# A change to a kernel

A Trainium2 kernel in raw Bass. Each change is traced through the code before it is run; then its result is given, and at the end why.

## The inputs

From the reference program:

~~~python
kernel_name = 'mk_conv_preact_d4_conv_nhwc128_r2_9071e2'
~~~

The reference program's inputs, by name, type and shape:

~~~text
x: float32 [16, 48, 48, 64]
L0_conv_Wf: float32 [64, 132]
L0_conv_bf: float32 [132]
L0_conv_k0: float32 [3, 3, 1, 64]
L0_conv_k1: float32 [5, 5, 1, 64]
L0_conv_k2: float32 [7, 7, 1, 64]
L0_conv_Wh: float32 [64, 64]
L0_conv_bh: float32 [64]
L0_conv_gamma: float32 [64]
L0_conv_beta: float32 [64]
L0_conv_Wp: float32 [64, 64]
L0_conv_bp: float32 [64]
L1_conv_ln_w: float32 [64]
L1_conv_ln_b: float32 [64]
L1_conv_w1: float32 [512, 64]
L1_conv_w2: float32 [64, 256]
L2_conv_A_kernel: float32 [64, 7, 7]
L2_conv_B_kernel: float32 [64, 7, 7]
L2_conv_gate_A_kernel: float32 [64, 7, 7]
L2_conv_gate_B_kernel: float32 [64, 7, 7]
L2_conv_W_out: float32 [64, 64]
L2_conv_b_out: float32 [64]
L3_conv_kernel: float32 [3, 3, 64, 64]
L3_conv_bias: float32 [64]
L3_conv_offset_w: float32 [3, 3, 64, 18]
L3_conv_offset_b: float32 [18]
~~~

## The kernel

This version passes the check below. Parts that the changes do not touch are left out, as marked.

~~~python
import concourse.bass as bass
from concourse import mybir
from collections import namedtuple
from contextlib import ExitStack
FP32 = mybir.dt.float32
BF16 = mybir.dt.bfloat16
I32 = mybir.dt.int32
U32 = mybir.dt.uint32
ALU = mybir.AluOpType
ACT = mybir.ActivationFunctionType
AX = mybir.AxisListType
B, H, W, C = 16, 48, 48, 64
# ... lines 13 to 16 left out
J = HW // 128
# ... lines 18 to 28 left out
BR, BC_ = H // PR, W // PC
# ... lines 30 to 38 left out
NI = 4
# ... lines 40 to 56 left out
def upto(eng, sem, value):
    if not isinstance(value, int) or value > 0:
        eng.wait_ge(sem, value)
# ... lines 60 to 63 left out
def sems(nc, ctx, names):
    handles = [nc.alloc_semaphore(name=n) for n in names.split()]
    def give_back():
        nc.clear_and_free_semaphores(handles)
        nc.all_engine_barrier()
    ctx.callback(give_back)
    return namedtuple("Semaphores", names)(*handles)
class Tensors:
    def __init__(self, nc, ctx, ins, out):
        def sb(name, shape, dt=FP32):
            return ctx.enter_context(nc.sbuf_tensor(name, shape, dt))
# ... lines 75 to 96 left out
        self.wa = sb("wa", [128, 256], BF16)
        self.wb1 = sb("wb1", [128, 256], BF16)
        self.wb2 = sb("wb2", [128, 256], BF16)
# ... lines 100 to 112 left out
def phase_prep(nc, T):
    I = T.ins
    with ExitStack() as ctx:
        def sb(name, shape, dt=FP32):
            return ctx.enter_context(nc.sbuf_tensor(name, shape, dt))
        S = sems(nc, ctx, "p_load p_taps p_const p_dve p_pe p_zero p_pad p_toep p_iota")
# ... lines 119 to 148 left out
        ps = ctx.enter_context(nc.psum_tensor("ps", [128, 512], FP32))
# ... lines 150 to 239 left out
        def _(dve):
# ... lines 241 to 268 left out
            link(v.tensor_tensor(T.wp[0:C, :], T.wp[0:C, :], ps[0:C, 0:C], ALU.subtract))
            link(v.tensor_tensor(T.wp[C:C + 1, :], bprow[C:C + 1, :], ps[C:C + 1, 128:128 + C], ALU.add))
# ... lines 271 to 314 left out
            for t in range(2):
                v.tensor_copy(T.wa[:, 128 * t:128 * t + 128], psb[:, t, :])
                v.tensor_copy(T.wb1[:, 128 * t:128 * t + 128], psb[:, 2 + t, :])
                v.tensor_copy(T.wb2[:, 128 * t:128 * t + 128], psb[:, 4 + t, :])
# ... lines 319 to 321 left out
        def _(pe):
            pe.wait_ge(S.p_pe, 1)
            nc.tensor.matmul(ps[0:C, 0:C], cmean[:, :], T.wp[0:C, :], start=True, stop=True)
            nc.tensor.matmul(ps[0:C + 1, 128:128 + C], beta65[:, :], wpr[0:C, :], start=True, stop=True).then_inc(S.p_pe, 1)
# ... lines 326 to 339 left out
class GroupNorm:
    USES = 4 * NI
    def __init__(self, nc, ctx, T):
        def sb(name, shape):
            return ctx.enter_context(nc.sbuf_tensor("gn_" + name, shape, FP32))
        self.nc, self.T = nc, T
# ... lines 346 to 352 left out
        self.S = sems(nc, ctx, "gn_squared gn_reduced gn_summed gn_var gn_std")
# ... lines 354 to 357 left out
    def act_square(self, act, xs, sq, i):
        upto(act, self.S.gn_reduced, i)
# ... lines 360 to 363 left out
    def pe_sum(self, pe, ps, np_, i):
        pe.wait_ge(self.S.gn_reduced, i + 1)
        ones = self.T.onesp if np_ == PP else self.T.onesg
        return self.nc.tensor.matmul(ps[0:np_, :], ones[0:np_, 0:np_], self.red[0:np_, :], start=True, stop=True).then_inc(self.S.gn_summed, 1)
    def pe_sum_wide(self, pe, ps, i):
        pe.wait_ge(self.S.gn_reduced, i + 1)
        return self.nc.tensor.matmul(ps, self.T.onesp[:, :], self.red[0:PP, :], start=True, stop=True).then_inc(self.S.gn_summed, 1)
# ... lines 371 to 375 left out
    def dve_var(self, dve, link, ps, np_, i):
# ... lines 377 to 379 left out
        link(v.tensor_reduce(ms, ps[0:np_, :].rearrange("p (g t) -> p g t", t=2), AX.X, ALU.add))
# ... lines 381 to 394 left out
    def rows(self, ap, np_, tiles):
        return bc(ap[0:np_, :], [np_, tiles, C], 1)
def pair_dma(nc, eng, tile, dram, n, sem, load):
    for h, part in enumerate(halves(tile)):
        side = dram[bass.ds(n, 1), h, :, :, :].rearrange("a w r c -> (a w) r c")
        with nc.allow_non_contiguous_dma(reason="256-byte rows"):
            eng.dma_start(part, side).then_inc(sem, 16) if load else eng.dma_start(side, part).then_inc(sem, 16)
def bank(t, np_, shape):
    n = 1
    for k in shape:
        n *= k
    names = " ".join("abc"[:len(shape)])
    sizes = dict(zip("abc", shape))
    return t[0:np_, 0:n].rearrange(f"p ({names}) -> p {names}", **sizes)
def conv_mms(nc, ps, lhs_of, rhs_of, reach):
    for k, off in enumerate(range(-reach, reach + 1)):
        last = nc.tensor.matmul(ps, lhs_of(off), rhs_of(off), start=(k == 0), stop=(off == reach))
    return last
class Stages:
    COUNT = 6
    def __init__(self, nc, ctx):
        self.sem = sems(nc, ctx, "stage").stage
    def enter(self, eng, G, i):
        upto(eng, self.sem, 4 * (G * self.COUNT + i))
    def leave(self, eng):
        eng.sem_inc(self.sem, 1)
class StageA:
    STEPS = [12, 4, 4] + [12, 8, 7] * (NI - 1) + [8, 6, 6] + [1, 1, 1]
    def __init__(self, nc, ctx, tmp, T, st, gn, pb):
        def sb(name, shape, dt=FP32):
            return tmp.enter_context(nc.sbuf_tensor("a_" + name, shape, dt))
        self.nc, self.T, self.st, self.gn = nc, T, st, gn
        self.S = sems(nc, ctx, "a_x_in0 a_x_in1 a_used a_xn a_xt_full a_xt_free a_q_full a_c_full a_q_free a_c_free a_q_out0 a_q_out1")
# ... lines 428 to 433 left out
        self.pst = [bank(pb[k], C + 1, (4, PP)) for k in range(2)]
        self.psq = bank(pb[2], PP, (6, C + 4))
        self.psc = bank(pb[3], PP, (8, C))
        self.psn = pb[4][:, 0:2 * C]
# ... lines 438 to 440 left out
        nc, T, S = self.nc, self.T, self.S
# ... lines 442 to 465 left out
    def act(self, act, G, k, between):
        nc, T, S, gn = self.nc, self.T, self.S, self.gn
# ... lines 468 to 477 left out
        if 1 <= k <= NI and p == 0:
            for g in range(6):
                act.wait_ge(S.a_xt_full, 24 * G + 6 * m + g + 1)
                ps = self.pst[g % 2]
                nc.scalar.activation(self.xt[:, 4 * g:4 * g + 4, :], ps, ACT.Copy)
                for h in (0, PITCH):
                    dst = apv(self.xm[:, :, :], 4 * g * PP + h + W - 1, [list(self.xm[:, :, :].ap[0]), [PP, 4], [-1, W]])
                    last = nc.scalar.activation(dst, ps[:, :, h:h + W], ACT.Copy)
# ... lines 486 to 505 left out
    def pe(self, pe, G, k):
        nc, T, S, gn = self.nc, self.T, self.S, self.gn
# ... lines 508 to 511 left out
        if 1 <= k <= NI and p == 0:
            pe.wait_ge(S.a_xn, NI * G + m + 1)
            for g in range(6):
                upto(pe, S.a_xt_free, 24 * G + 6 * m + g - 1)
# ... lines 516 to 520 left out
        if 1 <= k <= NI and p:
            for g in (0, 1) if p == 1 else (2, 3):
                pe.wait_ge(S.a_xt_free, 24 * G + 6 * m + -(-(6 * g + 6) // 4))
                upto(pe, S.a_q_free, 16 * G + 4 * m + g)
# ... lines 525 to 527 left out
                if g < 3:
                    pe.wait_ge(S.a_xt_free, 24 * G + 6 * m + 2 * g + 2)
                    upto(pe, S.a_c_free, 12 * G + 3 * m + g)
# ... lines 531 to 536 left out
    def dve(self, dve, link, G, k):
        nc, T, S, gn, v = self.nc, self.T, self.S, self.gn, self.nc.vector
# ... lines 539 to 557 left out
        if k < NI and p == 2:
            gn.dve_scale(dve, link, PP, i)
            xu = self.xn[:, k % 2, :, 0:C]
            v.tensor_tensor(xu, self.xs[:, k % 2, :, :], gn.rows(gn.a, PP, NR), ALU.mult).then_inc(S.a_used, 1)
            dve.wait_ge(S.a_used, NI * G + k + 1)
            v.tensor_tensor(xu, xu, gn.rows(gn.d, PP, NR), ALU.add).then_inc(S.a_xn, 1)
# ... lines 564 to 566 left out
class StageB:
    STEPS = [8] * 19
    def __init__(self, nc, ctx, tmp, T, st, pb):
        def sb(name, shape, dt=FP32):
            return tmp.enter_context(nc.sbuf_tensor("b_" + name, shape, dt))
        self.nc, self.T, self.st = nc, T, st
        self.S = sems(nc, ctx, "b_t00 b_t01 b_t10 b_t11 b_t20 b_t21 b_gap b_halo b_c0 b_c1 b_c2 b_g0 b_g1 b_g2 b_mir b_acc b_mean b_ctx b_gt")
        S = self.S
# ... lines 575 to 582 left out
        self.ps = [bank(pb[l], PP, (16, NR)) for l in range(3)]
        self.psm = [bank(pb[3 + k], PP, (16, NR)) for k in range(2)]
        self.psg = bank(pb[0], C, (NI,))
    def sp(self, sp, G, k):
        nc, T, S = self.nc, self.T, self.S
        def load(l, q):
            for hi in range(2):
                src = bass.AP(T.zl0.tensor, T.zl0.offset + ORG + PITCH * (1 - hi) - (W - 1) + BASE0[l] * PITCH + 4 * q * ZL0,
                              [[1, W], [ZL0, 4], [1, LB[l]]])
                dst = halves(self.tt[:, q % 2, OB[l]:OB[l] + 4 * LB[l]])[hi].rearrange("p (c t) -> p c t", c=4)
# ... lines 593 to 607 left out
    def pe(self, pe, G, k):
        nc, T, S = self.nc, self.T, self.S
        mid = slice(R0, R0 + NR)
# ... lines 611 to 615 left out
        for l in range(3):
# ... lines 617 to 622 left out
            upto(pe, self.done[l], 16 * G + q)
            for c in range(4):
# ... lines 625 to 632 left out
                last = conv_mms(nc, self.ps[l][:, NI * c:NI * c + NI, :], lhs, rhs, RD0[l])
            last.then_inc(self.full[l], 1)
        q = k - 2
        if 0 <= q < 16:
            upto(pe, S.b_acc, 16 * G + q - 1)
# ... lines 638 to 645 left out
    def act(self, act, G, k, between):
        nc, T, S = self.nc, self.T, self.S
        mid = slice(R0, R0 + NR)
        if k == 0:
            self.st.enter(act, G, 1)
        for l in range(3):
# ... lines 652 to 655 left out
            if l == 0:
                upto(act, S.b_acc, 16 * G + q - 3)
                dst = self.b1[:, q % 4, :, mid]
            elif l == 1:
                upto(act, S.b_mir, 16 * G + q - 2)
                dst = self.b2[:, q % 3, :, mid]
            else:
                upto(act, S.b_acc, 16 * G + q - 1)
                dst = self.b3[:, q % 2, :, :]
            nc.scalar.activation(dst, self.ps[l], ACT.Gelu).then_inc(self.done[l], 1)
# ... lines 666 to 671 left out
    def dve(self, dve, link, G, k):
        nc, T, S, v = self.nc, self.T, self.S, self.nc.vector
        mid = slice(R0, R0 + NR)
# ... lines 675 to 681 left out
        if 0 <= q < 16:
# ... lines 683 to 686 left out
            gate = [bc(T.R[:, C + 1 + l, :, mid], four, 1) for l in range(3)]
# ... lines 688 to 690 left out
            link(v.tensor_tensor(rc, x1, gate[0], ALU.mult))
            dve.wait_ge(S.b_mir, 16 * G + q + 1)
            link(v.tensor_tensor(self.tmp[:, :, :, :], pm, gate[1], ALU.mult))
            link(v.tensor_tensor(rc, rc, self.tmp[:, :, :, :], ALU.add))
            link(v.tensor_tensor(self.tmp[:, :, :, :], x3, gate[2], ALU.mult))
# ... lines 696 to 700 left out
class StageC:
    STEPS = [2, 8, 8, 4] + [8, 9, 12, 8] * (NI - 1) + [8, 1, 7, 6] + [6, 2, 1, 1]
    def __init__(self, nc, ctx, tmp, T, st, gn, pb):
        def sb(name, shape, dt=FP32):
            return tmp.enter_context(nc.sbuf_tensor("c_" + name, shape, dt))
        self.nc, self.T, self.st, self.gn = nc, T, st, gn
        self.S = sems(nc, ctx, "c_x_in0 c_x_in1 c_q_in0 c_q_in1 c_t_full c_t_free c_gw c_gwr c_m_full c_m_free c_xo c_sq c_var c_std c_aug c_x1 c_out0 c_out1")
# ... lines 708 to 717 left out
        self.pst = [bank(pb[k], C + 2, (4, PP)) for k in range(2)]
        self.psm = [bank(pb[2 + k], PP, (8, C)) for k in range(2)]
        self.psw = pb[4]
        self.psn = pb[4][:, 2 * C:4 * C]
# ... lines 722 to 729 left out
        nc, T, S = self.nc, self.T, self.S
# ... lines 731 to 761 left out
    def pe(self, pe, G, k):
        nc, T, S, gn = self.nc, self.T, self.S, self.gn
# ... lines 764 to 769 left out
        if 1 <= k <= NI and p == 0:
            pe.wait_ge(S.c_aug, NI * G + m + 1)
            for g in range(6):
                upto(pe, S.c_t_free, 48 * G + t2 + g - 1)
# ... lines 774 to 778 left out
        if k < NI and p == 1:
            upto(pe, S.c_gwr, NI * G + k)
# ... lines 781 to 783 left out
            for g in range(6):
                upto(pe, S.c_t_free, 48 * G + t1 + g - 1)
# ... lines 786 to 788 left out
        if 1 <= k <= NI and p == 2:
            for g in range(3):
                pe.wait_ge(S.c_t_free, 48 * G + t2 + 2 * g + 2)
                upto(pe, S.c_m_free, 24 * G + m2 + g - 1)
# ... lines 793 to 795 left out
        if k < NI and p == 2:
            pe.wait_ge(S.c_gwr, NI * G + k + 1)
            for g in range(3):
                pe.wait_ge(S.c_t_free, 48 * G + t1 + 2 * g + 2)
                upto(pe, S.c_m_free, 24 * G + m1 + g - 1)
# ... lines 801 to 807 left out
        nc, T, S, gn = self.nc, self.T, self.S, self.gn
# ... lines 809 to 817 left out
                nc.scalar.activation(self.xt[:, 4 * g:4 * g + 4, :], self.pst[g % 2][0:C + 1, :, :], ACT.Copy).then_inc(S.c_t_free, 1)
                if g == 0:
                    between()
        u, t1 = k % 2, self.turns(k, False, 6)
        if k < NI and p == 1:
            act.wait_ge(S.c_gw, NI * G + k + 1)
            nc.scalar.activation(T.wh[C:C + 1, u, :], self.psw[C:C + 1, 0:C], ACT.Copy).then_inc(S.c_gwr, 1)
            between()
            for g in range(6):
                act.wait_ge(S.c_t_full, 48 * G + t1 + g + 1)
                nc.scalar.activation(self.ct[:, 4 * g:4 * g + 4, :], self.pst[g % 2], ACT.Copy).then_inc(S.c_t_free, 1)
        if k < NI and p == 2:
            act.wait_ge(S.c_xo, NI * G + k + 1)
            nc.scalar.activation(self.sq[:, :, :], self.xo[:, u, :, 0:C], ACT.Square).then_inc(S.c_sq, 1)
        if k < NI and p == 3:
            act.wait_ge(S.c_var, NI * G + k + 1)
            nc.scalar.activation(self.rs[:, u, :], self.s2[:, u, :], ACT.Sqrt).then_inc(S.c_std, 1)
        if 1 <= k <= NI and p == 3:
            act.wait_ge(S.c_x1, NI * G + k)
            gn.act_square(act, self.xs[:, (k - 1) % 2, :, :], self.sq[:, :, :], gn.use(G, 1, k - 1))
        if k >= 2 and p == 0:
            gn.act_std(act, 128, gn.use(G, 1, k - 2))
        if k == NI + 1 and p == 3:
            act.wait_ge(S.c_t_free, 48 * (G + 1))
            self.st.leave(act)
    def dve(self, dve, link, G, k):
        nc, T, S, gn, v = self.nc, self.T, self.S, self.gn, self.nc.vector
        x_in, q_in = (S.c_x_in0, S.c_x_in1), (S.c_q_in0, S.c_q_in1)
        k, p = divmod(k, 4)
        if k == 0 and p == 0:
            self.st.enter(dve, G, 2)
        if 1 <= k <= NI and p == 2:
            m, m2 = k - 1, self.turns(k, True, 3)
            u = m % 2
            dve.wait_ge(x_in[u], 80 * G + 16 + 32 * (m // 2 + 1))
            if m:
                dve.wait_ge(gn.S.gn_reduced, gn.use(G, 1, m - 1) + 1)
            for g in range(3):
                dve.wait_ge(S.c_m_full, 24 * G + m2 + g + 1)
                v.tensor_tensor(self.sq[:, 8 * g:8 * g + 8, :], self.psm[(m2 + g) % 2],
                                bc(self.rs[:, u, 8 * g:8 * g + 8], [PP, 8, C], 2), ALU.mult).then_inc(S.c_m_free, 1)
            dve.wait_ge(S.c_m_free, 24 * G + m2 + 3)
            v.tensor_tensor(self.xs[:, u, :, :], self.xs[:, u, :, :], self.sq[:, :, :], ALU.add).then_inc(S.c_x1, 1)
            dve.wait_ge(S.c_x1, NI * G + m + 1)
        u, m1 = k % 2, self.turns(k, False, 3)
        s1, s2 = self.s1[:, :], self.s2[:, u, :]
        if k < NI and p == 2:
            dve.wait_ge(q_in[u], 80 * G + 16 + 32 * (k // 2 + 1))
            for g in range(3):
                dve.wait_ge(S.c_m_full, 24 * G + m1 + g + 1)
                v.tensor_tensor(self.xo[:, u, 8 * g:8 * g + 8, 0:C], self.qs[:, u, 8 * g:8 * g + 8, :], self.psm[(m1 + g) % 2], ALU.mult)\
                    .then_inc(S.c_m_free, 1)
            dve.wait_ge(S.c_m_free, 24 * G + m1 + 3)
            dve.sem_inc(S.c_xo, 1)
            link(v.tensor_reduce(s1, self.xo[:, u, :, 0:C], AX.X, ALU.add))
            link(v.tensor_scalar(s1, s1, 1.0 / C, None, ALU.mult))
            link(v.tensor_tensor(s1, s1, s1, ALU.mult))
            dve.wait_ge(S.c_sq, NI * G + k + 1)
            link(v.tensor_reduce(s2, self.sq[:, :, :], AX.X, ALU.add))
            link(v.scalar_tensor_tensor(s2, s2, 1.0 / C, s1, ALU.mult, ALU.subtract))
            v.tensor_scalar(s2, s2, 0.0, 1e-3, ALU.max, ALU.add).then_inc(S.c_var, 1)
        if k < NI and p == 3:
            dve.wait_ge(S.c_std, NI * G + k + 1)
            polished(nc, link, self.rs[:, u, :], self.rt[:, :], s2)
            v.tensor_tensor(self.xo[:, u, :, C], s2, self.rs[:, u, :], ALU.mult).then_inc(S.c_aug, 1)
        if 1 <= k <= NI and p == 3:
            gn.dve_sums(dve, PP, self.xs[:, (k - 1) % 2, :, :], self.sq[:, :, :], gn.use(G, 1, k - 1))
        if k >= 2 and p == 0:
            gn.dve_var(dve, link, self.psn, 128, gn.use(G, 1, k - 2))
        if k >= 2 and p == 1:
            gn.dve_scale(dve, link, 128, gn.use(G, 1, k - 2), T.norm1[:, k - 2, :, :])
        if k == NI + 1 and p == 3:
            self.st.leave(dve)
class StageL:
    HEAD = 2
    PER = 7
    STEPS = [14, 16] + [14, 7, 10, 10, 10, 9, 8] * (NI - 1) + [14, 8, 6, 10, 10, 8, 12] + [1]
    F = 4 * C
    def __init__(self, nc, ctx, tmp, T, st, gn, pb):
        def sb(name, shape, dt=FP32):
# ... lines 898 to 904 stand in the diff
        self.xn = sb("xn", [128, J, C])
# ... lines 906 to 912 stand in the diff
        self.gt = sb("gt", [128, J, 2, 128], BF16)
        self.ot = sb("ot", [128, J, C])
        self.s1, self.s2, self.rs, self.bs, self.sx2, self.am, self.fs, self.hm = \
            [sb(n, [128, J]) for n in ("s1", "s2", "rs", "bs", "sx2", "am", "fs", "hm")]
# ... lines 917 to 923 stand in the diff
    def loaded(self, eng, G, m):
        eng.wait_ge(self.lin[m % 3], 16 * (NI // 3 * (m // 3) + 1) + 16 * (2 if m % 3 == 0 else 1) * G)
    def sp(self, sp, G, k):
        nc, T, S = self.nc, self.T, self.S
        out = (S.l_out0, S.l_out1)
        def load(m):
            with nc.allow_non_contiguous_dma(reason="256-byte rows"):
                sp.dma_start(self.xs[:, m % 3, :, :], self.sd[bass.ds(G * NI + m, 1), :, :, :].rearrange("a p j c -> (a p) j c")).then_inc(self.lin[m % 3], 16)
        if k == 0:
            self.st.enter(sp, G, 3)
            for m in range(3):
                load(m)
        m, p = divmod(k - self.HEAD, self.PER)
        if k >= self.HEAD + self.PER and p == 2 or m == NI:
            m -= 1
            sp.wait_ge(S.l_x2, NI * G + m + 1)
            with nc.allow_non_contiguous_dma(reason="256-byte rows"):
                sp.dma_start(self.od[bass.ds(G * NI + m, 1), :, :, :].rearrange("a p j c -> (a p) j c"), self.xs[:, m % 3, :, :]).then_inc(out[m % 2], 16)
            if m + 3 < NI:
                sp.wait_ge(out[m % 2], 32 * G + 16)
                load(m + 3)
        if k == len(self.STEPS) - 1:
            for u in range(2):
                sp.wait_ge(out[u], 32 * (G + 1))
            self.st.leave(sp)
    def pe(self, pe, G, k):
        nc, T, S, gn = self.nc, self.T, self.S, self.gn
        NT = J // 6 + J // 3
        def h_transposes(m):
            pe.wait_ge(S.l_hq, NI * G + m + 1)
            for q in range(J // 6):
                i = m * NT + q
                upto(pe, S.l_tr_free, NI * NT * G + i - 1)
                for t in range(6):
                    last = nc.tensor.transpose(self.ptr[i % 2][:, t, :], self.hq[:, 6 * q + t, :, :].rearrange("p a c -> p (a c)"), T.identb[:, :])
                last.then_inc(S.l_tr_full, 1)
        def g_transposes(m, q):
            i = m * NT + J // 6 + q
            upto(pe, S.l_tr_free, NI * NT * G + i - 1)
            for t in range(6):
                last = nc.tensor.transpose(self.ptr[i % 2][:, t, :], self.gq[:, 3 * q + t // 2, 128 * (t % 2):128 * (t % 2) + 128], T.identb[:, :])
            last.then_inc(S.l_tr_full, 1)
        def products(m, q):
            pe.wait_ge(S.l_tr_free, NI * NT * G + m * NT + J // 6 + 2 * q + 2)
            upto(pe, S.l_o_free, 3 * NI * G + 3 * m + q)
            for t in range(6):
                for i in range(6):
                    last = nc.tensor.matmul(self.pso[:, t, :], self.gt[:, 6 * q + t, i % 2, :], T.w2q[:, i // 2, i % 2, :],
                                            start=(i == 0), stop=(i == 5))
            last.then_inc(S.l_o_full, 1)
        if k == 0:
            self.st.enter(pe, G, 3)
        if k == self.HEAD - 1:
            h_transposes(0)
        m, p = divmod(k - self.HEAD, self.PER)
        if k < self.HEAD or m == NI:
            return
        ahead = m < NI - 1
# ... lines 982 to 995 stand in the diff
            pe.wait_ge(S.l_gq, 2 * NI * G + 2 * m + 1)
            for q in range(3):
                g_transposes(m, q)
            products(m, 0)
        if p == 5:
            pe.wait_ge(S.l_gq, 2 * NI * G + 2 * m + 2)
            for q in range(3, 6):
                g_transposes(m, q)
            products(m, 1)
        if p == 6 and ahead:
            h_transposes(m + 1)
        if p == 6 and not ahead:
            products(m, 2)
        if p == 6 and not ahead:
            pe.wait_ge(S.l_o_full, 3 * NI * (G + 1))
            self.st.leave(pe)
    def act(self, act, G, k, between):
        nc, T, S, gn = self.nc, self.T, self.S, self.gn
        NT = J // 6 + J // 3
        def square_h(m):
            act.wait_ge(S.l_xn, NI * G + m + 1)
            nc.scalar.activation(self.ex[:, :, :], self.xn[:, :, :], ACT.Square).then_inc(S.l_sqh, 1)
        def std_h(m):
            act.wait_ge(S.l_var, NI * G + m + 1)
            nc.scalar.activation(self.rs[:, :], self.s2[:, :], ACT.Sqrt).then_inc(S.l_std, 1)
        def layer_norm(m):
            act.wait_ge(S.l_rstd, NI * G + m + 1)
            for j in range(J):
                last = nc.scalar.activation(self.xn[:, j, :], self.xn[:, j, :], ACT.Identity, scale=self.rs[:, j:j + 1], bias=self.bs[:, j:j + 1])
            last.then_inc(S.l_ln, 1)
        def h_out(m):
            for q in range(J // 6):
                i = m * NT + q
                act.wait_ge(S.l_tr_full, NI * NT * G + i + 1)
                nc.scalar.activation(self.ht[:, 6 * q:6 * q + 6, :], self.ptr[i % 2], ACT.Copy).then_inc(S.l_tr_free, 1)
        def g_out(m, q):
            i = m * NT + J // 6 + q
            act.wait_ge(S.l_tr_full, NI * NT * G + i + 1)
            dst = self.gt[:, 3 * q:3 * q + 3, :, :].rearrange("p j a t -> p (j a) t")
            nc.scalar.activation(dst, self.ptr[i % 2], ACT.Copy).then_inc(S.l_tr_free, 1)
        def g_scaled(m, half):
            if half == 0:
                act.wait_ge(S.l_fs, NI * G + m + 1)
            for j in range(J // 2 * half, J // 2 * (half + 1)):
                last = nc.scalar.activation(self.g[:, j, :], self.g[:, j, :], ACT.Copy, scale=self.fs[:, j:j + 1])
            last.then_inc(S.l_gs, 1)
        if k == 0:
            self.st.enter(act, G, 3)
            between()
            square_h(0)
            std_h(0)
        if k == 1:
            layer_norm(0)
            h_out(0)
            between()
        m, p = divmod(k - self.HEAD, self.PER)
        if m == NI:
            between()
        if k < self.HEAD or m == NI:
            return
        ahead = m < NI - 1
# ... lines 1057 to 1067 stand in the diff
        if p == 2:
            g_scaled(m, 0)
            if ahead:
                square_h(m + 1)
            g_scaled(m, 1)
            between()
            if ahead:
                std_h(m + 1)
        if p == 3 and ahead:
            layer_norm(m + 1)
        if p == 4:
            upto(act, S.l_o_full, 3 * (NI * G + m))
            for q in range(3):
                g_out(m, q)
                if q == 0:
                    between()
        if p == 5:
            for q in range(3, 6):
                g_out(m, q)
                if q == 3:
                    between()
        if p == 6 and ahead:
            h_out(m + 1)
            between()
        if p == 6 and not ahead:
            act.wait_ge(S.l_tr_free, NI * NT * (G + 1))
            self.st.leave(act)
    def dve(self, dve, link, G, k):
        nc, T, S, gn, v = self.nc, self.T, self.S, self.gn, self.nc.vector
        shape = [128, J, C]
        xn = self.xn[:, :, :]
        def quantise(val, e, out, done):
            link(v.tensor_scalar(e.bitcast(I32), val.bitcast(I32), 0x7F800000, None, ALU.bitwise_and))
            link(v.tensor_scalar(e, e, 2.0 ** -6, 1.5 * 2.0 ** 20, ALU.max, ALU.mult))
            link(v.tensor_tensor(val, val, e, ALU.add))
            last = v.tensor_tensor(out, val, e, ALU.subtract)
            last.then_inc(done, 1) if done is not None else link(last)
        def normalise(m):
            self.loaded(dve, G, m)
            link(v.tensor_tensor(xn, self.xs[:, m % 3, :, :], gn.rows(T.norm1[:, m, 0, :], 128, J), ALU.mult))
            v.tensor_tensor(xn, xn, gn.rows(T.norm1[:, m, 1, :], 128, J), ALU.add).then_inc(S.l_xn, 1)
            dve.wait_ge(S.l_xn, NI * G + m + 1)
            link(v.tensor_reduce(self.s1[:, :], xn, AX.X, ALU.add))
            link(v.tensor_scalar(self.s1[:, :], self.s1[:, :], -1.0 / C, None, ALU.mult))
            link(v.tensor_tensor(self.hm[:, :], self.s1[:, :], self.s1[:, :], ALU.mult))
            dve.wait_ge(S.l_sqh, NI * G + m + 1)
            link(v.tensor_reduce(self.s2[:, :], self.ex[:, :, :], AX.X, ALU.add))
            link(v.scalar_tensor_tensor(self.s2[:, :], self.s2[:, :], 1.0 / C, self.hm[:, :], ALU.mult, ALU.subtract))
            v.tensor_scalar(self.s2[:, :], self.s2[:, :], 0.0, 1e-5, ALU.max, ALU.add).then_inc(S.l_var, 1)
        def rstd_h(m):
            dve.wait_ge(S.l_std, NI * G + m + 1)
            polished(nc, link, self.rs[:, :], self.hm[:, :], self.s2[:, :])
            v.tensor_tensor(self.bs[:, :], self.s1[:, :], self.rs[:, :], ALU.mult).then_inc(S.l_rstd, 1)
        def h_scaled(m):
            dve.wait_ge(S.l_ln, NI * G + m + 1)
            link(v.tensor_tensor(xn, xn, bc(T.lnw[:, :], shape, 1), ALU.mult))
            link(v.tensor_tensor(xn, xn, bc(T.lnb[:, :], shape, 1), ALU.add))
            link(v.tensor_reduce(self.hm[:, :], xn, AX.X, ALU.max, apply_absolute_value=True))
            link(v.tensor_scalar(self.hm[:, :], self.hm[:, :], 1e-12, 1.0 / FP8_MAX, ALU.max, ALU.mult))
            link(v.reciprocal(self.s2[:, :], self.hm[:, :]))
            link(v.tensor_tensor(xn, xn, bc(self.s2[:, :], shape, 2), ALU.mult))
        def h_quantised(m):
            link(v.tensor_tensor(self.sx2[:, :], self.hm[:, :], self.hm[:, :], ALU.mult))
            quantise(xn, self.ex[:, :, :], self.hq[:, :, 0, :], None)
# ... lines 1132 to 1141 stand in the diff
            link(v.tensor_tensor(am, am, self.sx2[:, :], ALU.mult))
            link(v.tensor_scalar(so, am, 1e-12, 1.0 / FP8_MAX, ALU.max, ALU.mult))
            link(v.reciprocal(fs, so))
            v.tensor_tensor(fs, fs, self.sx2[:, :], ALU.mult).then_inc(S.l_fs, 1)
        def g_quantised(m, half):
            part = slice(J // 2 * half, J // 2 * (half + 1))
            dve.wait_ge(S.l_gs, 2 * NI * G + 2 * m + half + 1)
            quantise(self.g[:, part, :], self.eg[:, :, :], self.gq[:, part, :], S.l_gq)
            dve.wait_ge(S.l_gq, 2 * NI * G + 2 * m + half + 1)
        def result(m, q):
            dve.wait_ge(S.l_o_full, 3 * NI * G + 3 * m + q + 1)
            v.tensor_tensor(self.ot[:, 6 * q:6 * q + 6, :], self.pso, bc(self.so[:, m % 2, 6 * q:6 * q + 6], [128, 6, C], 2), ALU.mult).then_inc(S.l_o_free, 1)
            if q < 2:
                return
            dve.wait_ge(S.l_o_free, 3 * NI * G + 3 * (m + 1))
            xs = self.xs[:, m % 3, :, :]
            v.tensor_tensor(xs, xs, self.ot[:, :, :], ALU.add).then_inc(S.l_x2, 1)
            dve.wait_ge(S.l_x2, NI * G + m + 1)
        if k == 0:
            self.st.enter(dve, G, 3)
            normalise(0)
        if k == 1:
            rstd_h(0)
            h_scaled(0)
            h_quantised(0)
        m, p = divmod(k - self.HEAD, self.PER)
        if k < self.HEAD or m == NI:
            return
        ahead = m < NI - 1
        if p == 0:
            g_of(m)
        if p == 1:
            g_scale(m)
            if m:
                result(m - 1, 2)
        if p == 2 and ahead:
            normalise(m + 1)
        if p == 3:
            g_quantised(m, 0)
            if ahead:
                rstd_h(m + 1)
        if p == 4:
            g_quantised(m, 1)
        if p == 5:
            result(m, 0)
            if ahead:
                h_scaled(m + 1)
        if p == 6:
            if ahead:
                h_quantised(m + 1)
            result(m, 1)
        if p == 6 and not ahead:
            result(m, 2)
        if p == 6 and not ahead:
            self.st.leave(dve)
class StageD:
    @staticmethod
    def steps(n):
        return [14, 0, 0, 0] + [38, 0, 0, 0] + [9, 9, 9, 10] * n + [12, 0, 0, 0]
    def __init__(self, nc, ctx, tmp, T, st, gn, pb):
        def sb(name, shape, dt=FP32):
            return tmp.enter_context(nc.sbuf_tensor("d_" + name, shape, dt))
        self.nc, self.T, self.st, self.gn = nc, T, st, gn
        self.S = sems(nc, ctx, "n_in0 n_in1 n_done n_out d_wd0 d_wd1 d_x0 d_x1 d_conv d_c d_e d_bt d_ga d_gc d_abs d_exp d_sp d_h d_at d_e2 d_zz")
        S = self.S
        self.x_in, self.p_in = (S.n_in0, S.n_in1), (S.d_x0, S.d_x1)
        self.px = sb("px", [KP, 2, BR, BC_, C])
        self.wd = sb("wd", [KP, C, 3, WIN])
        self.gas = sb("gas", [WIN, C, 4])
        xs1 = sb("xs1", [NH, NR + 6, C])
        xs0 = sb("xs0", [NH, NR + 6, C])
        self.xs = [t[:, :, :] for t in (xs0, xs1)]
        self.xo = sb("xo", [NH, HC, 4, C])
        self.c1 = self.px[0:C, 0, 0, 0:6, :].rearrange("p b c -> p (b c)")
        self.sq, self.eg = T.spare, T.gate
        self.ab = T.spare.rearrange("p j c -> p (j c)").rearrange("p (c k) -> p c k", c=C)
        self.psx = [t.rearrange("p (c k) -> p c k", k=64) for t in (pb[0][0:NPAT, :], pb[1][0:NPAT, :])]
        self.pga = pb[2][0:WIN, 0:256].rearrange("p (c k) -> p c k", k=4)
        self.pgt = pb[2][0:C, 256:256 + 4 * WIN].rearrange("p (a b k) -> p a b k", a=2, b=2)
        self.psn = pb[4][:, 6 * C:8 * C]
    def sp(self, sp, P, k):
        nc, T, S = self.nc, self.T, self.S
# ... lines 1224 to 1232 left out
        def store(m):
# ... lines 1234 to 1236 left out
            rows = [((ym - 3) % 4, 4, BR, ym, (ym + 1) // 4, 0) for ym in range(4)]
            rows += [(H - 3, 1, 3, 0, 0, 1), (0, 1, 1, 3, 12, 1), (1, 1, 2, 0, 13, 1)]
            for y, dy, n, ym, yd, across in rows:
# ... lines 1240 to 1278 left out
    def pe(self, pe, P, k):
        nc, T, S, gn = self.nc, self.T, self.S, self.gn
# ... lines 1281 to 1283 left out
        def conv(c):
            if m == 0 and c % 4 == 0:
                pe.wait_ge((S.d_wd0, S.d_wd1)[c // 4], 16 * (P.turn + 1))
            upto(pe, S.d_bt, 8 * (P.base + m) + c - 1)
# ... lines 1288 to 1304 left out
        if 0 <= m < P.n and p == 3:
            if n >= 2:
                pe.wait_ge(S.d_gc, P.base + P.turn + n - 1)
            for ch in range(C):
                rhs = self.px[:, m % 2, 0:BR:BR - 1, 0:BC_:BC_ - 1, ch]
                last = nc.tensor.matmul(self.pga[:, ch, :].rearrange("p (a b) -> p a b", a=2), self.wd[:, ch, 2, :], rhs, start=True, stop=True)
# ... lines 1311 to 1325 left out
    def act(self, act, P, k, between):
        nc, T, S, gn = self.nc, self.T, self.S, self.gn
# ... lines 1328 to 1334 left out
        def gate(c):
            turn = 8 * (P.base + m) + c
            act.wait_ge(S.d_c, turn + 1)
            upto(act, S.d_bt, turn - 1)
# ... lines 1339 to 1347 left out
        if 0 <= m < P.n:
            gate(2 * p)
            between()
            gate(2 * p + 1)
# ... lines 1352 to 1355 left out
        if n >= 1 and p == (0 if m == P.n else 3):
# ... lines 1357 to 1363 left out
            if m < P.n:
                last = nc.scalar.activation(self.gas[:, :, :], self.pga, ACT.Copy)
            last.then_inc(S.d_gc, 1)
        if 0 <= m < P.n and p == 3:
            ab, i = self.ab, P.base + m
            upto(act, S.d_h, i)
# ... lines 1370 to 1383 left out
    def dve(self, dve, link, P, k):
        nc, T, S, gn, v = self.nc, self.T, self.S, self.gn, self.nc.vector
# ... lines 1386 to 1391 left out
        def normalise():
            i = gn.of(P, 0, k)
            gn.dve_scale(dve, link, NH, i)
            link(v.tensor_tensor(xs, xs, gn.rows(gn.a, NH, NR + 6), ALU.mult))
            upto(dve, S.n_out, 224 * (P.base + k))
# ... lines 1397 to 1439 left out
        T, S, v = self.T, self.S, self.nc.vector
# ... lines 1441 to 1445 left out
class StageF:
# ... lines 1447 to 1449 left out
    def __init__(self, nc, ctx, tmp, T, st, gn, pb):
        def sb(name, shape, dt=FP32):
            return tmp.enter_context(nc.sbuf_tensor("f_" + name, shape, dt))
        self.nc, self.T, self.st, self.gn = nc, T, st, gn
        self.S = sems(nc, ctx, "f_in0 f_in1 f_pad f_one f_ta_full f_ta_free f_zz f_m_full f_m_free f_y_full f_y_free f_x3 f_xn f_dup f_off f_o_free "
                               "f_idx f_cw f_x3_out f_edge f_table f_i_out")
        S = self.S
# ... lines 1457 to 1460 left out
        self.ht = sb("ht", [C + 2, HW])
# ... lines 1462 to 1471 left out
        self.pth = [pb[k][0:C, 0:3 * NPAT].rearrange("p (i a b) -> p i a b", i=3, a=BR) for k in range(2)]
        self.pta = [bank(pb[k], 128, (4, NH)) for k in range(2)]
        self.pm = bank(pb[2], NH, (8, C))
        self.py = bank(pb[3], 128, (J // 2, 54))
        self.po = bank(pb[4], 128, (J, KK, 2))
        self.psn = pb[4][:, J * KK * 2:J * KK * 2 + 2 * C]
# ... lines 1478 to 1490 left out
    def sp(self, sp, P, k):
        nc, T, S = self.nc, self.T, self.S
# ... lines 1493 to 1497 left out
        def table(m):
            xn = self.xn[:, :, 0, :]
            row = list(xn.ap[0])
            for dy in range(2):
                for dx in range(2):
                    for h in range(2):
                        dst = self.tab[P.base + m][1 - dy:1 - dy + H, 1 - dx + NR * h:1 - dx + NR * h + NR, (2 * dy + dx) * C:(2 * dy + dx + 1) * C]
                        src = apv(xn, h * row[0], [[2 * row[0], H], [2 * C, NR], [1, C]])
                        with nc.allow_non_contiguous_dma(reason="256-byte rows"):
# ... lines 1507 to 1545 left out
    def pe(self, pe, P, k):
        nc, T, S, gn = self.nc, self.T, self.S, self.gn
# ... lines 1548 to 1550 left out
        def h_turn(g):
            upto(pe, S.f_ta_free, 14 * P.base + self.turn_h(a) + g - 1)
# ... lines 1553 to 1555 left out
        def x_turn(g):
# ... lines 1557 to 1559 left out
            upto(pe, S.f_ta_free, 14 * P.base + self.turn_x(P, b) + g - 1)
# ... lines 1561 to 1563 left out
        def out_turn(g):
            if g == 0:
                pe.wait_ge(S.f_zz, P.base + a + 1)
            upto(pe, S.f_m_free, 3 * (P.base + a) + g)
            hv = self.ht[:, :].rearrange("c (p j) -> c j p", j=NR)
# ... lines 1569 to 1571 left out
        def taps(half, n0, n1):
            if n0 == 0:
                if half == 0:
                    pe.wait_ge(S.f_ta_free, 14 * P.base + self.turn_x(P, c) + 6)
                upto(pe, S.f_y_free, 2 * (P.base + c) + half)
# ... lines 1577 to 1583 left out
        def combine():
            pe.wait_ge(S.f_y_free, 2 * (P.base + c) + 2)
            upto(pe, S.f_o_free, P.base + c)
# ... lines 1587 to 1632 left out
    def act(self, act, P, k, between):
        nc, T, S, gn = self.nc, self.T, self.S, self.gn
        j, p = divmod(k, 3)
        a, b, c = j, j - 1, j - 2
        def taps(half):
            act.wait_ge(S.f_y_full, 2 * (P.base + c) + half + 1)
            upto(act, S.f_off, P.base + c)
# ... lines 1640 to 1668 left out
        if p == 0:
            if new:
                if a:
                    act.wait_ge(S.f_m_full, 3 * (P.base + a))
                for g in range(8):
                    act.wait_ge(S.f_ta_full, 14 * P.base + self.turn_h(a) + g + 1)
                    base = (PR - 1 - g // 2) * W + PC - 1 - 3 * (g % 2)
                    hd = self.ht[0:C, :]
# ... lines 1677 to 1713 left out
    def dve(self, dve, link, P, k):
        nc, T, S, gn, v = self.nc, self.T, self.S, self.gn, self.nc.vector
        j, p = divmod(k, 3)
        xs = self.xs[:, j % 2, :, :]
        if k == 0:
            self.st.enter(dve, P.G, P.stage + 1)
            v.memset(self.ht[C:C + 2, :], 1.0).then_inc(S.f_one, 1)
        if p == 0 and j < P.n:
            dve.wait_ge(S.f_ta_free, 14 * P.base + self.turn_h(j) + 8)
            hd, zz = self.ht[0:C, :], T.zz[:, 96 * (P.first + j):96 * (P.first + j) + 96].rearrange("c (a r b w) -> c a r b w", a=2, r=PR, b=2)
# ... lines 1724 to 1735 left out
        if p == 2 and j < P.n:
# ... lines 1737 to 1739 left out
            upto(dve, S.f_table, 128 * (P.base + j))
# ... lines 1741 to 1743 left out
            link(v.tensor_tensor(xn, xs, gn.rows(gn.a, NH, NR), ALU.mult))
            v.tensor_tensor(xn, xn, gn.rows(gn.d, NH, NR), ALU.add).then_inc(S.f_xn, 1)
# ... lines 1746 to 1750 left out
    def places(self, dve, link, P, m):
        nc, T, S, v = self.nc, self.T, self.S, self.nc.vector
        MAGIC = 1.5 * 2.0 ** 23
        dve.wait_ge(S.f_off, P.base + m + 1)
        upto(dve, S.f_i_out, 32 * (P.base + m))
# ... lines 1756 to 1773 left out
class Deform:
# ... lines 1775 to 1777 left out
    def __init__(self, nc, ctx, T, pv, pw, pc):
        def sb(name, shape, dt=FP32):
            return ctx.enter_context(nc.sbuf_tensor("e_" + name, shape, dt))
        self.nc, self.T = nc, T
        self.S = sems(nc, ctx, "e_i_in0 e_i_in1 e_xr_in0 e_xr_in1 e_cw e_g0a e_g0b e_g1a e_g1b e_vw e_add e_v_full e_v_free e_o_full e_res e_out e_one")
        S = self.S
# ... lines 1784 to 1792 left out
        self.psv = bank(pv, 128, (4, 128))
        self.psw = pw[0:C, 0:128]
        self.pso = pw[:, 128:512].rearrange("p (b c) -> p b c", b=6)
        self.cwp = bank(pc, 128, (J // 2, KK, 4))
# ... lines 1797 to 1800 left out
    def load(self, sp, i, F, tables, places):
        nc, T, S, f = self.nc, self.T, self.S, F.S
# ... lines 1803 to 1814 left out
        with nc.allow_non_contiguous_dma(reason="256-byte rows"):
            sp.dma_start(self.xr[:, u, :, :], self.x3t[i]).then_inc(self.xr_in[u], 16)
    def store(self, sp, i):
        nc, S = self.nc, self.S
        sp.wait_ge(S.e_res, 3 * (i + 1) + 1)
        with nc.allow_non_contiguous_dma(reason="256-byte rows"):
            sp.dma_start(self.outd[i], self.xr[:, i % 2, :, :]).then_inc(S.e_out, 16)
    def pool(self, pool, t):
        nc, T, S = self.nc, self.T, self.S
# ... lines 1824 to 1837 left out
        nc, T, S = self.nc, self.T, self.S
# ... lines 1839 to 1844 left out
        last = nc.tensor.matmul(o, self.vt5[:, :], T.wk5[:, :], start=False, stop=True)
# ... lines 1846 to 1848 left out
        nc, T, S = self.nc, self.T, self.S
# ... lines 1850 to 1861 left out
        nc, S = self.nc, self.S
# ... lines 1863 to 1869 left out
        nc, S, v = self.nc, self.S, self.nc.vector
# ... lines 1871 to 1891 left out
        S, v = self.S, self.nc.vector
# ... lines 1893 to 1903 left out
    for G, group in enumerate(sizes):
# ... lines 1905 to 1913 left out
    for G, group in enumerate(PARTS):
# ... lines 1915 to 1936 left out
    order, clock, due, tiles, ready, loaded, tables, stored, copies = [], 0.0, 0.0, 0, 0, 0, 0, 0, 0
    last = Deform.TILES - 1
# ... lines 1939 to 1956 left out
        tiles = t + 1
# ... lines 1958 to 1986 left out
def body(nc, T):
    with ExitStack() as ctx:
        pb = [ctx.enter_context(nc.psum_tensor(f"e_p{n}", [128, 512], FP32)) for n in ("v", "w", "c")]
        E = Deform(nc, ctx, T, *pb)
        gn = GroupNorm(nc, ctx, T)
        st = Stages(nc, ctx)
        T.R = ctx.enter_context(nc.sbuf_tensor("region", [PP, C + 4, NI, RW], FP32))
        flat = T.R[:, :, :, :].rearrange("p c b r -> p (c b r)")
        T.H = flat[0:NPAT, 0:NI * C * NPOS].rearrange("p (m c k) -> p m c k", m=NI, c=C)
        T.spare = flat[0:NH, NI * C * NPOS:NI * C * NPOS + NR * C].rearrange("p (j c) -> p j c", j=NR)
        T.gate = flat[0:NPAT, NI * C * NPOS + NR * C:NI * C * NPOS + NR * C + 16 * NPOS].rearrange("p (u c k) -> p u c k", u=2, c=8)
        T.zz = ctx.enter_context(nc.sbuf_tensor("d_zz", [C, NI * 96], FP32))[:, :]
# ... lines 1999 to 2054 left out
        T = Tensors(nc, ctx, ins, out)
# ... lines 2056 to 2076 left out
~~~

## The check

Each version is built for the chip and then run in the instruction-level simulator with its race detector on. The run must end, and the outputs must be finite and agree with the reference within bounds. A version can fail by a data race, a semaphore race, a deadlock, NaN or inf, wrong values, a read of memory that it has not written, or a refusal by the build. The simulator fills memory that was never written with NaN and refuses most reads of bytes that still belong to an earlier tile. The race detector takes semaphore waits and drains, with what follows from them, as order. Queue order serves between TensorE's matmuls and transposes, except in the row-tile case below; on another engine it does not order a compute instruction's write after an earlier compute instruction's read, whatever the distance. It also counts as data races, when nothing orders them, two engines on one PSUM bank and 32-partition quadrant, reads included; two matmuls from different row tiles of one tiling mode into one bank and quadrant; and two Pool instructions in which different Q7 cores both read or both write the same 16 partitions, the cores being counted from each operand's start partition. A wait on an engine's compute instruction covers its earlier compute instructions. Most reads of SBUF or PSUM bytes last written under another tensor's name are refused, padding included.

## Change 1, to the kernel above

~~~diff
--- before.py
+++ after.py
@@ -898,7 +898,7 @@
             return tmp.enter_context(nc.sbuf_tensor("l_" + name, shape, dt))
         F = self.F
         self.nc, self.T, self.st, self.gn = nc, T, st, gn
-        self.S = sems(nc, ctx, "l_in0 l_in1 l_in2 l_xn l_sqh l_var l_std l_rstd l_ln l_hq l_tr_free l_tr_full l_ab_full l_relu l_fs l_gs l_g "
+        self.S = sems(nc, ctx, "l_in0 l_in1 l_in2 l_xn l_sqh l_var l_std l_rstd l_ln l_hq l_tr_free l_tr_full l_a_full l_ab_full l_relu l_fs l_gs l_g "
                                "l_gq l_o_full l_o_free l_x2 l_out0 l_out1")
         S = self.S
         self.xs = sb("xs", [128, 3, J, C])
@@ -906,7 +906,7 @@
         self.ex = sb("ex", [128, J, C])
         self.hq = sb("hq", [128, J, 2, C], BF16)
         self.ht = sb("ht", [128, J, 128], BF16)
-        self.ra = sb("ra", [128, 3, F])
+        self.ra = sb("ra", [128, 2, 2 * F])
         self.g = sb("g", [128, J, F])
         self.eg = sb("eg", [128, J // 2, F])
         self.gq = sb("gq", [128, J, F], BF16)
@@ -917,7 +917,7 @@
         self.so = sb("so", [128, 2, J])
         T.norm1 = sb("norm1", [128, NI, 2, C])
         self.ptr = [pb[k][:, :].bitcast(BF16)[:, 0:768].rearrange("p (a b) -> p a b", a=6) for k in range(2)]
-        self.pab = [bank(pb[k], 128, (2, F)) for k in range(4)]
+        self.pga, self.pvb = ([bank(pb[2 * u + h], 128, (2, F)) for u in range(2)] for h in range(2))
         self.pso = bank(pb[4], 128, (6, C))
         self.lin = (S.l_in0, S.l_in1, S.l_in2)
         self.sd, self.od = (t.rearrange("b (j p) c -> b p j c", p=128) for t in (T.x1, T.x2))
@@ -982,14 +982,15 @@
         if p == 0:
             pe.wait_ge(S.l_tr_free, NI * NT * G + m * NT + J // 6)
             for j in range(0, J, 2):
-                upto(pe, S.l_g, NI * J * G + J * m + max(j - 2, 0))
-                two = [(j + r, self.pab[(j + r) % 4], slice(C * r, C * r + C)) for r in range(2)]
-                for n, ps, rows in two:
-                    nc.tensor.matmul(ps[:, 0, :], self.ht[rows, n, :], T.wa[rows, :], start=True, stop=True)
-                for n, ps, rows in two:
-                    nc.tensor.matmul(ps[:, 1, :], self.ht[rows, n, :], T.wb2[rows, :], start=True, stop=False)
-                for n, ps, rows in two:
-                    nc.tensor.matmul(ps[:, 1, :], self.ht[:, n, :], T.wb1[:, :], start=False, stop=True).then_inc(S.l_ab_full, 1)
+                i, u = j // 2, j // 2 % 2
+                upto(pe, S.l_g, NI * J // 2 * G + J // 2 * m + max(i - 1, 0))
+                lo, hi = slice(0, C), slice(C, 2 * C)
+                nc.tensor.matmul(self.pga[u][:, 0, :], self.ht[lo, j, :], T.wa[lo, :], start=True, stop=True)
+                nc.tensor.matmul(self.pvb[u][:, 1, :], self.ht[hi, j + 1, :], T.wb2[hi, :], start=True, stop=False)
+                nc.tensor.matmul(self.pga[u][:, 1, :], self.ht[hi, j + 1, :], T.wa[hi, :], start=True, stop=True).then_inc(S.l_a_full, 1)
+                nc.tensor.matmul(self.pvb[u][:, 1, :], self.ht[:, j + 1, :], T.wb1[:, :], start=False, stop=True)
+                nc.tensor.matmul(self.pvb[u][:, 0, :], self.ht[lo, j, :], T.wb2[lo, :], start=True, stop=False)
+                nc.tensor.matmul(self.pvb[u][:, 0, :], self.ht[:, j, :], T.wb1[:, :], start=False, stop=True).then_inc(S.l_ab_full, 1)
             if m:
                 products(m - 1, 2)
         if p == 4:
@@ -1057,11 +1058,11 @@
         if p == 3 or p == 6 and not ahead:
             between()
         if p == 0:
-            for j in range(J):
-                act.wait_ge(S.l_ab_full, NI * J * G + J * m + j + 1)
-                upto(act, S.l_g, NI * J * G + J * m + max(j - 2, 0))
-                nc.scalar.activation(self.ra[:, j % 3, :], self.pab[j % 4][:, 0, :], ACT.Relu).then_inc(S.l_relu, 1)
-                if j == 0:
+            for i in range(J // 2):
+                act.wait_ge(S.l_a_full, NI * J // 2 * G + J // 2 * m + i + 1)
+                upto(act, S.l_g, NI * J // 2 * G + J // 2 * m + max(i - 1, 0))
+                nc.scalar.activation(self.ra[:, i % 2, :].rearrange("p (r f) -> p r f", r=2), self.pga[i % 2], ACT.Relu).then_inc(S.l_relu, 1)
+                if i == 0:
                     between()
         if p == 1:
             between()
@@ -1132,10 +1133,11 @@
             v.tensor_copy(self.hq[:, :, 1, :], self.hq[:, :, 0, :]).then_inc(S.l_hq, 1)
             dve.wait_ge(S.l_hq, NI * G + m + 1)
         def g_of(m):
-            for j in range(J):
-                dve.wait_ge(S.l_relu, NI * J * G + J * m + j + 1)
-                v.tensor_tensor(self.g[:, j, :], self.ra[:, j % 3, :], self.pab[j % 4][:, 1, :], ALU.mult).then_inc(S.l_g, 1)
-            dve.wait_ge(S.l_g, NI * J * G + J * (m + 1))
+            for i in range(J // 2):
+                dve.wait_ge(S.l_relu, NI * J // 2 * G + J // 2 * m + i + 1)
+                dve.wait_ge(S.l_ab_full, NI * J // 2 * G + J // 2 * m + i + 1)
+                v.tensor_tensor(self.g[:, 2 * i:2 * i + 2, :], self.ra[:, i % 2, :].rearrange("p (r f) -> p r f", r=2), self.pvb[i % 2], ALU.mult).then_inc(S.l_g, 1)
+            dve.wait_ge(S.l_g, NI * J // 2 * G + J // 2 * (m + 1))
         def g_scale(m):
             am, so, fs = self.am[:, :], self.so[:, m % 2, :], self.fs[:, :]
             link(v.tensor_reduce(am, self.g[:, :, :], AX.X, ALU.max, apply_absolute_value=True))
~~~

### Trace

1. The diff, hunk by hunk.
 - Semaphores: `l_a_full` is added to StageL.
 - `self.ra` goes from [128, 3, F] to [128, 2, 2 * F].
 - `self.pab` (four banks, each holding A and B of one j) becomes `self.pga` and `self.pvb` (two banks each, holding A or B of a pair of j).
 - PE `p == 0`: six matmuls per pair in a new order, with `l_a_full` after the third and `l_ab_full` after the sixth, and the `l_g` wait recounted in pairs.
 - ACT `p == 0`: one Relu per pair, over a whole `pga` bank.
 - DVE `g_of`: one multiply per pair, over a whole `pvb` bank, waiting on `l_relu` and `l_ab_full`.

2. Sizes. C = 64, F = 4 * C = 256, NI = 4, and J = 48 * 48 / 128 = 18, so there are 9 pairs per m. `bank(pb[k], 128, (2, F))` covers 512 fp32, which is exactly one 2 KiB bank. In the generator, h = 0 gives `pga` = pb[0], pb[2], and h = 1 gives `pvb` = pb[1], pb[3]. The inner list is built while its h is current, so there is no late-binding fault. Each matmul writes 256 columns inside one bank.

3. `ra` space and names. Per partition it goes from 3 * 256 * 4 = 3072 bytes to 2 * 512 * 4 = 4096 bytes, a growth of 1 KiB; the total cannot be formed from the printed lines. One semaphore more is small against the 256 on the core, of which some are reserved. The `rearrange("p (r f) -> p r f", r=2)` of a 512-element row gives [128, 2, 256], which matches both the PSUM view and `self.g[:, 2 * i:2 * i + 2, :]`.

4. Counts. `NI * J // 2` is 36 and `J // 2` is 9. With G = 0, m = 0: pair 0 takes u = 0 and waits for `l_g` at 0. Pair 1 takes u = 1, also 0. Pair 2 reuses u = 0 and waits for `l_g` >= 1, meaning pair 0 was multiplied. Pair 5 waits for 4 and reuses pair 3's banks, and pair 8 waits for 7, freeing pair 6. At m = 1, pair 0 waits for 9, which is all of m = 0. Each of the three semaphores rises 9 per m, and 36 per G agrees. These waits close on counts.

5. Does ACT read `pga` before both halves are written? It waits for `l_a_full` >= i + 1, attached to the third matmul, which follows the first in the queue. By the check's rule a wait on an engine's compute instruction covers its earlier compute instructions. So the read follows both writes.

6. Is `ra` overwritten early? Slot i % 2 was last used by pair i - 2, and ACT waits for `l_g` >= i - 1, which says that pair's multiply has finished. For pair 8 that is 7, so pair 6 is done. Closed.

7. Does DVE's multiply see finished data, and is it legal? It waits for `l_relu` and `l_ab_full` at i + 1, the latter on the sixth matmul. It has one SBUF input and one PSUM input, within the Trainium skill's PSUM page, which allows a VectorE instruction one tensor input from PSUM. PE's return to either bank waits on `l_g`; that multiply itself waited for the Relu, so the ACT read of `pga` is ordered too. While ACT reads `pga[u]`, PE's remaining three matmuls write `pvb[u]`, another bank. Closed.

8. Do the start flags destroy a sum in `pvb[u]`? Second matmul: column half 1, start, clearing the bank's bits. Fourth: adds to half 1 and ends that group. Fifth: start on half 0, clearing the bits again but no data. Sixth: adds to half 0. Half 1 was complete before the clear, so its data stays. In `pga[u]` both matmuls overwrite and neither accumulates. The values are right in queue order. The row halves also pair correctly: `lo` of j with `wa[lo]`, `hi` of j + 1 with `wa[hi]`, as before.

9. Row tiles in `pga[u]`. The first matmul is `self.pga[u][:, 0, :], self.ht[lo, j, :], T.wa[lo, :]`: partitions 0 to 63, row tile 0. The third is `self.pga[u][:, 1, :], self.ht[hi, j + 1, :], T.wa[hi, :]`: partitions 64 to 127, row tile 64. Both are 64-row tiles of one mode with 128 output partitions, and both write the same bank (pb[0] at i = 0) in all four quadrants. Does anything separate them? The only instruction between is the second matmul, on `hi` into `pvb[u]`, which is itself a 64-row tile. It needs row tile 64 and not row tile 0, so it holds the third behind itself but not behind the first.

10. Could queue order close step 9? The check accepts TensorE queue order except across row tiles of one tiling mode in one bank and quadrant. The skill's TensorE page describes small matmuls on distinct row groups as running concurrently, starting about 4 ns apart. Its PSUM page states that two TensorE writes from different row tiles into one bank and quadrant raise the collision, and that software must order them. Disjoint columns do not help, since the conflict is by bank. No semaphore wait or drain lies between the two lines. The removed code put j and j + 1 in separate banks `(j + r) % 4`, so its half-row matmuls never shared a bank across row tiles. The question stays open and becomes the failure.

11. Row tiles in `pvb[u]`. The second matmul (`hi`) and the fifth (`lo`) also share a bank across row tiles, but the fourth, `self.ht[:, j + 1, :]`, uses all 128 rows and stands between. It takes the whole array, sharing row tile 64 with the second and row tile 0 with the fifth, so queue order runs from second to fourth to fifth. This pair has a link that the pair in `pga` lacks.

12. Weighing. Space, counts, slots, accumulate flags and cross-engine reads hold as far as the printed lines show. The conflict of step 9 occurs at the very first pair (pb[0], G = 0, m = 0, i = 0) and again at each later pair, on every schedule, because no wait separates the two matmuls. The forecast is a data race report: a PSUM bank conflict between the first and third matmuls, from different row tiles.

Verdict before the run: it fails with a data race (chance of passing: 6 in 100).

### Result

The version failed with a data race.

~~~text
PsumBankConflict: PSUM bank conflict (core 0): PE WRITE(l_p0) and the earlier PE WRITE(l_p0) both use PSUM bank 3, partitions 0-31, and nothing orders them: the earlier instruction is PE instruction #1441 and engine PE is only synchronized with PE instructions through #1440. PSUM collision: two Tensor Engine matmuls from different row tiles (stationary operands at SBUF partitions 0 and 64, tiling mode 64x128) write the same PSUM bank quadrant (partitions 0-127 and 0-127) without ordering. The PE array runs different row tiles of one tiling mode concurrently; on trn2 this is NRT error 1004 (PSUM_COLLISION) at 4 or more fp32 columns per matmul and silently wrong sums at 1-2 columns.
Prior Instruction I-12380 :  PE Matmult wait:S[l_tr_free]>=3 out=[dt.float32@l_p0_set:[[512, 128], [1, 256]]] in=[dt.bfloat16@wa_set:[[256, 64], [1, 256]], dt.bfloat16@l_ht_set:[[2304, 64], [1, 128]]] start_tensor_calc=True stop_tensor_calc=True tile_size=(64, 128) tile_position=(0, 0) 
Current Instruction I-12382 :  PE Matmult out=[dt.float32@l_p0_set+256:[[512, 128], [1, 256]]] in=[dt.bfloat16@wa_set+16384:[[256, 64], [1, 256]], dt.bfloat16@l_ht_set+147584:[[2304, 64], [1, 128]]] start_tensor_calc=True stop_tensor_calc=True tile_size=(64, 128) tile_position=(64, 0)  update:S[l_a_full]++1
~~~

## Trying a fix

Steps 9 and 10 found this fault. The prior instruction I-12380 is the `lo` matmul into `self.pga[u][:, 0, :]`, PE #1441, tile position (0, 0); the current one, I-12382, is the `hi` matmul at `l_p0_set+256`, position (64, 0). A 128-row matmul must stand between the two in the queue.

~~~diff
--- before.py
+++ after.py
@@ -987,9 +987,9 @@
                 lo, hi = slice(0, C), slice(C, 2 * C)
                 nc.tensor.matmul(self.pga[u][:, 0, :], self.ht[lo, j, :], T.wa[lo, :], start=True, stop=True)
+                nc.tensor.matmul(self.pvb[u][:, 0, :], self.ht[lo, j, :], T.wb2[lo, :], start=True, stop=False)
+                nc.tensor.matmul(self.pvb[u][:, 0, :], self.ht[:, j, :], T.wb1[:, :], start=False, stop=True)
+                nc.tensor.matmul(self.pga[u][:, 1, :], self.ht[hi, j + 1, :], T.wa[hi, :], start=True, stop=True).then_inc(S.l_a_full, 1)
                 nc.tensor.matmul(self.pvb[u][:, 1, :], self.ht[hi, j + 1, :], T.wb2[hi, :], start=True, stop=False)
-                nc.tensor.matmul(self.pga[u][:, 1, :], self.ht[hi, j + 1, :], T.wa[hi, :], start=True, stop=True).then_inc(S.l_a_full, 1)
-                nc.tensor.matmul(self.pvb[u][:, 1, :], self.ht[:, j + 1, :], T.wb1[:, :], start=False, stop=True)
-                nc.tensor.matmul(self.pvb[u][:, 0, :], self.ht[lo, j, :], T.wb2[lo, :], start=True, stop=False)
-                nc.tensor.matmul(self.pvb[u][:, 0, :], self.ht[:, j, :], T.wb1[:, :], start=False, stop=True).then_inc(S.l_ab_full, 1)
+                nc.tensor.matmul(self.pvb[u][:, 1, :], self.ht[:, j + 1, :], T.wb1[:, :], start=False, stop=True).then_inc(S.l_ab_full, 1)
             if m:
                 products(m - 1, 2)
~~~

Both `lo` matmuls now come first, then the 128-row matmul of j, then both `hi` ones, then that of j + 1. So each bank has a full-array matmul between its row tiles, as step 11 required. Half 0 of `pvb[u]` is complete before half 1's start flag clears the bits. `l_a_full` still follows both `pga[u]` writes, and `l_ab_full` is last. Counts and space are unchanged. The remaining risk is a second fault hidden behind this early stop. Chance of passing: 93 in 100.

The patched version failed with a data race.

~~~text
PsumBankConflict: PSUM bank conflict (core 0): PE WRITE(l_p0) and the earlier PE WRITE(l_p0) both use PSUM bank 3, partitions 0-31, and nothing orders them: the earlier instruction is PE instruction #1441 and engine PE is only synchronized with PE instructions through #1440. PSUM collision: two Tensor Engine matmuls from different row tiles (stationary operands at SBUF partitions 0 and 64, tiling mode 64x128) write the same PSUM bank quadrant (partitions 0-127 and 0-127) without ordering. The PE array runs different row tiles of one tiling mode concurrently; on trn2 this is NRT error 1004 (PSUM_COLLISION) at 4 or more fp32 columns per matmul and silently wrong sums at 1-2 columns. Order the two with a semaphore wait, or put them on different banks. (neuron-cc's scheduler fences such pairs, in a pass concourse does not run; Tile serializes the accesses to each PSUM bank.)
[cut]
~~~

### A second try, on top of the first

The first try had the right pair but its patch fell short. The report still names PE #1441 as unordered and PE as synchronised only through #1440, although a 128-row matmul now stands in between; so such a matmul is no order, and step 11's link fails too. The message is cut before its instruction lines; the later one is likely the `hi` matmul into `self.pga[u][:, 1, :]`. The same slip stands in `pvb[u]`, between `wb2[lo, :]` and `wb2[hi, :]`. The repair needs a semaphore wait or one row tile per bank. `hq` copies its half, so `ht` repeats its rows; the original applied `rows` of `wa` and `wb2` by parity of j to one mapping, so their halves must agree. Hence `lo` can serve all of `pga`, and `hi` every `wb2` matmul, without a wait.

~~~diff
--- before.py
+++ after.py
@@ -987,7 +987,7 @@
                 lo, hi = slice(0, C), slice(C, 2 * C)
                 nc.tensor.matmul(self.pga[u][:, 0, :], self.ht[lo, j, :], T.wa[lo, :], start=True, stop=True)
-                nc.tensor.matmul(self.pvb[u][:, 0, :], self.ht[lo, j, :], T.wb2[lo, :], start=True, stop=False)
+                nc.tensor.matmul(self.pvb[u][:, 0, :], self.ht[hi, j, :], T.wb2[hi, :], start=True, stop=False)
                 nc.tensor.matmul(self.pvb[u][:, 0, :], self.ht[:, j, :], T.wb1[:, :], start=False, stop=True)
-                nc.tensor.matmul(self.pga[u][:, 1, :], self.ht[hi, j + 1, :], T.wa[hi, :], start=True, stop=True).then_inc(S.l_a_full, 1)
+                nc.tensor.matmul(self.pga[u][:, 1, :], self.ht[lo, j + 1, :], T.wa[lo, :], start=True, stop=True).then_inc(S.l_a_full, 1)
                 nc.tensor.matmul(self.pvb[u][:, 1, :], self.ht[hi, j + 1, :], T.wb2[hi, :], start=True, stop=False)
                 nc.tensor.matmul(self.pvb[u][:, 1, :], self.ht[:, j + 1, :], T.wb1[:, :], start=False, stop=True).then_inc(S.l_ab_full, 1)
~~~

Within stage L the 64-row matmuls on pb[0] and pb[2] are now all on row tile 0, and those on pb[1] and pb[3] all on row tile 64, the same split as in the passing kernel. Counts, flags and space stay. The new risks are that the unprinted halves of `wa` or `wb2` differ, or that a 64-row matmul after a 128-row one in `pvb[u]` is refused. The passing kernel's parity scheme speaks against the first, and the one-mode wording of the message against the second. Chance of passing: 88 in 100.

The patched version passed the check.

The pass confirms one row tile per bank in `p == 0`, results within bounds with the other weight halves, whose filling stands in left-out lines, and a 64-row matmul after a 128-row one in `pvb[u]`; the patched version was not run on a chip. It cures the fault and adds no wait. It gives up row tile 64 for the odd `wa` matmul and row tile 0 for the even `wb2` matmul, and `l_a_full` now follows the fourth matmul. The first try's "must stand between" is false: the check takes no order from a 128-row matmul. The second try's "needs a semaphore wait or one row tile per bank" leaves out a drain, which the check also takes as order.

## Why change 1 failed

The rule goes by bank and quadrant, as the Trainium skill's PSUM page has it: two matmuls from different row tiles of one tiling mode that write one bank and quadrant need a semaphore wait or a drain between them, even for disjoint columns. The check takes no TensorE queue order between two such matmuls. The first try's run bears out that a 128-row matmul between the two does not supply that order.

Before the change, `(j + r) % 4` with `slice(C * r, C * r + C)` kept even n on the lower rows in banks 0 and 2, and odd n on the upper rows in banks 1 and 3. No bank saw both row tiles within `p == 0`.

A chip would be harmed too: the skill and the message give error 1004 at 4 or more columns, and these matmuls write 256 (not run).

The trace in hindsight. Step 9, with step 10, decided it. Step 11 is false where it lets the 128-row fourth matmul link the second to the fifth: the first try put such a matmul between the two writes to `pga[u]`, and the conflict stayed. So to the check `pvb[u]` in the failing version had the same fault, though no printed message names that pair. The patched version puts both `wb2` matmuls on `hi` and needs no such link. Step 4 has a slip: four semaphores (`l_a_full`, `l_ab_full`, `l_relu` and `l_g`), not three, rise 9 per m; its conclusion stands. The space total that step 3 left open was settled by the build.

To carry over. When a change packs outputs of half-height matmuls into the same quadrants of one PSUM bank, compare the start partitions of their stationary operands: different row tiles of one tiling mode need a semaphore wait or a drain between them, or separate banks or quadrants, even for disjoint columns, and the check does not accept a full-height matmul between them as order.
